# A change to a kernel

A Trainium2 kernel in raw Bass. Each change is traced through the code before it is run; then its result is given, and at the end why.

## The inputs

The reference program's inputs, by name, type and shape:

~~~text
x: float32 [12500, 128]
src: int32 [412500]
dst: int32 [412500]
edge_attr_64: float32 [412500, 64]
edge_weight: float32 [412500]
L0_gnn_W_msg_w: float32 [128, 192]
L0_gnn_W_msg_b: float32 [128]
L0_gnn_W_msg2_w: float32 [128, 128]
L0_gnn_W_msg2_b: float32 [128]
L0_gnn_W_apply_w: float32 [128, 256]
L0_gnn_W_apply_b: float32 [128]
L1_gnn_W_self: float32 [128, 128]
L1_gnn_b_self: float32 [128]
L1_gnn_W_nb: float32 [128, 128]
L1_gnn_b_nb: float32 [128]
L1_gnn_gamma: float32 [128]
L1_gnn_beta: float32 [128]
~~~

## The kernel

This version passes the check below. Parts that the changes do not touch are left out, as marked.

~~~python
import concourse.bass as bass
from concourse import mybir
from contextlib import ExitStack
F32 = mybir.dt.float32
BF16 = mybir.dt.bfloat16
I32 = mybir.dt.int32
ALU = mybir.AluOpType
ACT = mybir.ActivationFunctionType
AX = mybir.AxisListType
ds = bass.ds
P = 128
N = 12500
E = 412500
DE = 64
G = 4
TILES_SB = 32
T = -(-E // (P * TILES_SB)) * TILES_SB
EP = T * P
NG = T // G
NBODY = NG // 8
NPOOL = T // TILES_SB
NTF, NREST = divmod(N, P)
NBATCH = -(-(N + P) // (P * G))
NT = NBATCH * G
NP = NT * P
LEN = EP // P
BIG = 3.4028234e38
LN_EPS = 1e-5
NORM_EPS = 1e-9
FILLS = -(-T // 512)
WS = ["wn", "wa1", "w2", "wa2", "wself", "wnb"]
BS = ["b_msg", "b2", "b_apply", "b_self", "b_nb", "gamma", "beta"]
def gnn(nc, x, edge_t, src_ring, dst_halo, dst_tiles, tile_base, weight_flat, mats, we, rows, out):
    p_table = nc.dram_tensor("p_table", (NP, P), F32, kind="Internal").ap()
    h_table = nc.dram_tensor("h_table", (NP, P), F32, kind="Internal").ap()
    ht_rows = nc.dram_tensor("ht_rows", (NBATCH * P, G * P), F32, kind="Internal").ap()
    self_rows = nc.dram_tensor("self_rows", (NP, P), F32, kind="Internal").ap()
    coef_flat = [nc.dram_tensor(n, (EP,), F32, kind="Internal").ap() for n in ("inv_flat", "alpha_flat")]
    with ExitStack() as ctx:
        def sb(name, shape, dt=F32):
            return ctx.enter_context(nc.sbuf_tensor(name, shape, dt))
        def sem(name):
            return ctx.enter_context(nc.semaphore(name))
# ... lines 44 to 50 left out
        idx = sb("idx", [P, 2, 4 * G], I32)
# ... lines 52 to 59 left out
        onec = sb("onec", [P, 1])
# ... lines 61 to 67 left out
        keep = sb("keep", [P, 4])
# ... lines 69 to 72 left out
        def bias_rows(n):
            return bias3[:, bias_at[n]:bias_at[n] + 1, :].to_broadcast([P, G, P])
        def over4(n):
            return brow[:, BS.index(n):BS.index(n) + 1, :].to_broadcast([P, G, P])
        def four(ap):
            return ap.rearrange("p (t f) -> p t f", f=P)
        def flat(ap):
            return ap.rearrange("p t f -> p (t f)")
        def tiles(ap):
            return [ap[:, t * P:(t + 1) * P] for t in range(G)]
        def batch(c):
            return ds(c * (G * P), G * P)
        def q_rows(c):
            return xq[:, ds(c * G, G), :]
        def q_tile(c, t):
            return flat(xq[:, ds(c * G + t, 1), :])
        def u_tile(c, t):
            return acc[:, ds(c * (G * P) + t * P, P)]
        def of_tile(arr, c, t):
            return arr[:, ds(c * G + t, 1)]
        def scan_arrays(room):
            halo = room[:, 0:LEN + 2].bitcast(I32)
            eq = room[:, 3 * LEN + 2:3 * LEN + 2 + (LEN + 2) // 2].bitcast(BF16)[:, 0:LEN + 1]
            return halo, room[:, 0:LEN], room[:, LEN + 2:2 * LEN + 2], room[:, 2 * LEN + 2:3 * LEN + 2], eq
        cnt_arrays = scan_arrays(acc)
        soft_arrays = scan_arrays(flat(xq[:, :, :]))
        place = [work[:, 512 * n:512 * n + 512] for n in range(10)]
        stage = four(work[:, 10 * 512:])
        wgt = work[:, 10 * 512:10 * 512 + LEN]
# ... lines 102 to 108 left out
        banks = [ctx.enter_context(nc.psum_tensor(f"bank{i}", [P, G * P], F32)) for i in range(8)]
        ps_z, ps_m1t, ps_m2, ps_agg = banks[0:2], banks[2:4], banks[4:6], banks[6:8]
        ps_nb = banks[2:6]
        names = """weights_loaded counts_in_loaded soft_in_loaded tile_arrays_loaded pad_zeroed constants_made
# ... lines 113 to 117 left out
            counts_made z_in_psum z_ready m1t_in_psum m1t_ready m2_in_psum m2_ready onehot0_ready sums0_in_psum sums0_added
            x1_sums_copied x1_in_psum x1_added var1_ready root1_ready normed1_ready h2_ready sums_zeroed1
            h2_turned h2t_ready self_in_psum self_ready
            onehot1_ready sums1_in_psum sums1_added
            squares_ready norms_in_psum norm_root_ready nb_sums_copied nb_in_psum u_ready
            unit_arg_ready unit_root_ready var2_ready root2_ready centred_ready scaled_ready fin_ready""".split()
        S = {n: sem(n) for n in names}
# ... lines 125 to 128 left out
        s_rows = [[sem(f"rows{layer}_gathered_{k}") for k in range(8)] for layer in range(2)]
        s_idx = [S2["idx0_loaded"], S2["idx1_loaded"]]
        block = ctx.enter_context(nc.Block())
        def later(c, lag=1):
            return not isinstance(c, int) or c >= lag
        def each(eng, count, body):
            body(0)
            with eng.Fori(1, count) as c:
                body(c)
        def rounds(eng, body, slots, lag=0):
            for c in range(slots):
                body(c, c, 0)
            with eng.Fori(1, NBATCH // slots) as i:
                for h in range(slots):
                    body(slots * i + h, h, i)
            for c in range(NBATCH // slots * slots, NBATCH + lag):
                body(c, c % slots, c // slots)
        def pairs(eng, body, lag=0):
            rounds(eng, body, 2, lag)
        def used(slots, h):
            return (NBATCH - 1 - h) // slots + 1
        def has(c, lag=0):
            return not isinstance(c, int) or 0 <= c - lag < NBATCH
        def before(c, h, i):
            return c - 1, 1 - h, (i if h else i - 1)
        def bodies(eng, body, between=()):
            between = dict(between)
            body(0)
            at = 1
            for stop in [*sorted(between), NBODY]:
                if stop > at:
                    with eng.Fori(at, stop) as i:
                        body(i)
                at = stop
                if stop in between:
                    between[stop]()
            body(NBODY)
        def live(i, k, lag):
            return not isinstance(i, int) or 0 <= 8 * i + k - lag < NG
        class Order:
            def __init__(self, eng, s):
                self.eng, self.s, self.start, self.n = eng, s, 0, 0
            def link(self, ins):
                self.n += 1
                ins.then_inc(self.s, 1)
                self.eng.wait_ge(self.s, self.start + self.n)
            def rounds(self, body, slots):
                start = self.start + self.n
                def counted(c, h, i):
                    self.start, self.n = start + c, 0
                    body(c, h, i)
                    assert self.n == 1
                rounds(self.eng, counted, slots)
                self.start, self.n = start + NBATCH, 0
        STRIDE = 8
        at_step = [1 + STRIDE * (n + 1) for n in range(11)]
        parts = [0, 24, 48, 72, NTF]
        @block.sync
        def _(sp):
            def tiled(table, t0, t1):
                return table[t0 * P:t1 * P, :].rearrange("(t p) f -> p t f", p=P)
            def table_rows(table, c):
                return table[ds(c * (G * P), G * P), :].rearrange("(t p) f -> p t f", p=P)
# ... lines 192 to 203 left out
            def store_p(c, h, i):
                if has(c):
                    sp.wait_ge(S["ht0_ready"], c + 1)
                    sp.dma_start(ht_rows[ds(c * P, P), :], ht0[h]).then_inc(S2["ht_stored"][h], 16)
                if has(c, 1):
                    c, h, i = before(c, h, i)
                    sp.wait_ge(S["p_ready"], c + 1)
                    sp.dma_start(table_rows(p_table, c), four(p_out[h])).then_inc(S2["p_stored"][h], 16)
            pairs(sp, store_p, lag=1)
            def store_scalars(n):
                sp.wait_ge(S["scalars_ready"], n + 1)
                tot = (cnt_arrays, soft_arrays)[n][3]
                sp.dma_start(coef_flat[n].rearrange("(p l) -> p l", p=P), tot).then_inc(S["scalars_stored"], 16)
            def stage_scalars(n):
                whole = T // P
                sp.wait_ge(S["scalars_stored"], 16 * n + 16)
                sp.dma_start(stage[:, 0:whole, :], coef_flat[n][0:whole * P * P].rearrange("(b t e) -> t b e", t=P, e=P)).then_inc(S["scalars_staged"], 16)
                sp.dma_start(stage[0:T - whole * P, whole, :], coef_flat[n][whole * P * P:EP].rearrange("(t e) -> t e", e=P)).then_inc(S["scalars_staged"], 16)
            def load_idx(layer, half, h, free):
                if free is not None:
                    sp.wait_ge(free, 4 * half - 4)
                sp.dma_start(idx[:, h, :], src_ring[ds(half, 1), :, :].rearrange("a p t -> (a p) t")).then_inc(s_idx[layer][h], 16)
            def loads0(i):
                for h in range(2):
                    half = 2 * i + h
                    if later(i):
                        load_idx(0, half, h, S["z_ready"])
                    for c in range(2):
                        chunk = 2 * half + c
                        if later(chunk, 2):
                            sp.wait_ge(S["z_in_psum"], 2 * chunk - 2)
                        sp.dma_start(ef_ring[0:DE, c * 1024:(c + 1) * 1024],
                                     edge_t[ds(chunk, 1), :, :].rearrange("a p t -> (a p) t")).then_inc(S2["edges_loaded"][c], 16)
            def load_soft():
                sp.wait_ge(S["coef_filled"], FILLS)
                sp.dma_start(soft_arrays[0], dst_halo).then_inc(S["soft_in_loaded"], 16)
                sp.dma_start(wgt, weight_flat.rearrange("(p l) -> p l", p=P)).then_inc(S["soft_in_loaded"], 16)
            def reload_x():
                sp.wait_ge(S["pad_zeroed"], 3)
                for n in range(4):
                    sp.dma_start(xq[:, parts[n]:parts[n + 1], :], tiled(x, parts[n], parts[n + 1])).then_inc(S["x_reloaded"], 16)
                sp.dma_start(xq[0:NREST, NTF, :], x[NTF * P:N, :]).then_inc(S["x_reloaded"], 16)
            for h in range(2):
                load_idx(0, h, h, None)
            store_scalars(0)
            stage_scalars(0)
            sp.wait_ge(S["ring_zeroed"], 1)
            loads0(0)
            at = 1
            for stop, what in ((2, load_soft), (at_step[-1] + 1, lambda: store_scalars(1)), (at_step[-1] + 5, reload_x), (NPOOL, None)):
                with sp.Fori(at, stop) as i:
                    loads0(i)
                at = stop
                if what:
                    what()
            def load_ht(c, h, i):
                if later(c, 4):
                    sp.wait_ge(S["x1_in_psum"], c - 3)
                elif h < 2:
                    sp.wait_ge(S["z_in_psum"], NG)
                else:
                    sp.wait_ge(S["m1t_in_psum"], NG)
                sp.dma_start(ht_in[h], ht_rows[ds(c * P, P), :]).then_inc(S2["ht_loaded"][h], 16)
            rounds(sp, load_ht, 4)
            sp.wait_ge(S["sums0_added"], T)
            stage_scalars(1)
            for h in range(2):
                load_idx(1, h, h, None)
            def store_h2(c, h, i):
                sp.wait_ge(S["h2_ready"], c + 1)
                sp.dma_start(table_rows(h_table, c), four(h2_out[h])).then_inc(S2["h2_stored"][h], 16)
            rounds(sp, store_h2, 4)
            for h in range(4):
                sp.wait_ge(S2["h2_stored"][h], 16 * used(4, h))
            def beside1(c, h, i):
                if has(c):
                    if later(c, 2):
                        sp.wait_ge(S["h2_turned"], c - 1)
                    sp.dma_start(four(h2_in[h]), table_rows(h_table, c)).then_inc(S2["h2_loaded"][h], 16)
                if has(c, 2):
                    sp.wait_ge(S["self_ready"], c - 1)
                    sp.dma_start(table_rows(self_rows, c - 2), four(self_out[h])).then_inc(S2["self_stored"][h], 16)
                if later(c):
                    for half in range(2):
                        load_idx(1, 2 * c + half, half, S["sums1_in_psum"])
            pairs(sp, beside1, lag=2)
            with sp.Fori(NBATCH + 2, NPOOL) as i:
                for h in range(2):
                    load_idx(1, 2 * i + h, h, S["sums1_in_psum"])
            for h in range(2):
                sp.wait_ge(S2["self_stored"][h], 16 * used(2, h))
            def load_self(c, h, i):
                if later(c, 4):
                    sp.wait_ge(S["u_ready"], c - 3)
                sp.dma_start(four(self_in[h]), table_rows(self_rows, c)).then_inc(S2["self_loaded"][h], 16)
            rounds(sp, load_self, 4)
            def store_out(c, h, i):
                sp.wait_ge(S["fin_ready"], c + 1)
                if isinstance(c, int) and (c + 1) * G > NTF:
                    for t in range(c * G, NTF):
                        sp.dma_start(out[t * P:(t + 1) * P, :], four(fin[h])[:, t - c * G, :]).then_inc(S2["out_stored"][h], 16)
                    sp.dma_start(out[NTF * P:N, :], four(fin[h])[0:NREST, NTF - c * G, :]).then_inc(S2["out_stored"][h], 16)
                else:
                    sp.dma_start(table_rows(out, c), four(fin[h])).then_inc(S2["out_stored"][h], 16)
            pairs(sp, store_out)
            extra = NTF - NTF // G * G
            for h in range(2):
                sp.wait_ge(S2["out_stored"][h], 16 * (used(2, h) + (extra if (NBATCH - 1) % 2 == h else 0)))
        @block.gpsimd
        def _(pool):
            pool.memset(xq[:, NTF:NT, :], 0.0).then_inc(S["pad_zeroed"], 1)
            pool.memset(we_sb[:, :], 0.0).then_inc(S["pad_zeroed"], 1)
            pool.memset(ident[:, :], 0.0).then_inc(S["pool_order"], 1)
            pool.iota(iota[:, :], [[1, P]], base=0, channel_multiplier=0,
                      allow_small_or_imprecise_dtypes=True).then_inc(S["constants_made"], 1)
            pool.memset(ones_b[:, :], 1.0).then_inc(S["constants_made"], 1)
            pool.memset(onec[:, :], 1.0).then_inc(S["constants_made"], 1)
            pool.memset(eps[:, :], LN_EPS).then_inc(S["constants_made"], 1)
            pool.memset(zeroc[:, :], 0.0).then_inc(S["constants_made"], 1)
            pool.wait_ge(S["pool_order"], 1)
            pool.affine_select(out=ident[:, :], in_=ident[:, :], compare_op=ALU.not_equal, fill=1.0,
                               base=0, pattern=[[-1, P]], channel_multiplier=1).then_inc(S["constants_made"], 1)
            pool.memset(ef_ring, 0.0).then_inc(S["ring_zeroed"], 1)
            def gather(layer, table, i):
                for h in range(2):
                    pool.wait_ge(s_idx[layer][h], 16 * i + 16)
                    pool.sem_inc(S["pool_turns"], 1)
                    for k in range(4):
                        for j in range(G):
                            pool.indirect_dma_start(
                                out=rows_ring[:, 16 * h + G * k + j, :], out_offset=None, in_=table[:, :],
                                in_offset=bass.IndirectOffsetOnAxis(ap=idx[:, h, G * k + j:G * k + j + 1], axis=0),
                            ).then_inc(s_rows[layer][4 * h + k], 16)
            pool.wait_ge(S["bias_ready"], 1)
            for h in range(2):
                pool.wait_ge(S2["p_stored"][h], 16 * used(2, h))
                pool.wait_ge(S2["ht_stored"][h], 16 * used(2, h))
            each(pool, NPOOL, lambda i: gather(0, p_table, i))
            with pool.Fori(0, NBATCH) as c:
                pool.wait_ge(S["x1_sums_copied"], c + 1)
                pool.sem_inc(S["pool_turns"], 1)
                pool.tensor_copy(acc[:, batch(c)], zeroc[:, :].to_broadcast([P, G * P])).then_inc(S["sums_zeroed1"], 1)
            for h in range(4):
                pool.wait_ge(S2["h2_stored"][h], 16 * used(4, h))
            each(pool, NPOOL, lambda i: gather(1, h_table, i))
            with pool.Fori(0, NBATCH) as c:
                pool.wait_ge(S["centred_ready"], c + 1)
                pool.sem_inc(S["pool_turns"], 1)
                u4 = four(acc[:, batch(c)])
                pool.tensor_tensor(u4, u4, over4("gamma"), ALU.mult).then_inc(S["scaled_ready"], 1)
        @block.scalar
        def _(act):
# ... lines 356 to 372 left out
            def fill(n):
                for q in range(FILLS):
                    act.wait_ge(S["scalars_turned"], n * FILLS + q + 1)
                    width = min(512, T - 512 * q)
                    act.activation(coef[:, 512 * q:512 * q + width], ps_m1t[q % 2][:, 0:width], ACT.Copy).then_inc(S["coef_filled"], 1)
# ... lines 378 to 382 left out
            act.wait_ge(S["scalars_stored"], 16)
            act.activation(acc[:, at0:at1], zeroc[:, :].to_broadcast([P, at1 - at0]), ACT.Copy).then_inc(S["sums_zeroed0"], 1)
            fill(0)
            def layer0(i):
# ... lines 387 to 397 left out
                            act.wait_ge(S["sums0_in_psum"], g - 1)
                        act.activation(m2_sb[slot], ps_m2[slot][:, :], ACT.Relu).then_inc(S["m2_ready"], 1)
            def exponentials():
                act.wait_ge(S["less_max_ready"], 1)
                act.activation(wgt, wgt, ACT.Exp).then_inc(S["exp_ready"], 1)
            bodies(act, layer0, {at_step[4]: exponentials})
            def copy_sums(copied, read):
                def body(c, h, i):
                    if later(c, 2):
                        act.wait_ge(read, c - 1)
                    act.activation(sums_in[h], acc[:, batch(c)], ACT.Copy).then_inc(copied, 1)
                pairs(act, body)
            act.wait_ge(S["z_in_psum"], NG)
            act.wait_ge(S["sums0_added"], T)
            copy_sums(S["x1_sums_copied"], S["x1_in_psum"])
# ... lines 413 to 415 left out
            def table_h2(c, h, i):
                act.wait_ge(S["normed1_ready"], c + 1)
                if later(c, 4):
                    act.wait_ge(S2["h2_stored"][h], 16 * i)
                act.activation(h2_out[h], normed1[h % 2], ACT.Relu).then_inc(S["h2_ready"], 1)
            rounds(act, table_h2, 4)
            def self_part(c, h, i):
                act.wait_ge(S["h2_turned"], c + 1)
                if later(c, 2):
                    act.wait_ge(S["self_in_psum"], c - 1)
                act.activation(h2t[h], ps_m1t[h][:, :], ACT.Copy).then_inc(S["h2t_ready"], 1)
                act.wait_ge(S["self_in_psum"], c + 1)
                if later(c, 2):
                    act.wait_ge(S2["self_stored"][h], 16 * i)
                act.activation(self_out[h], ps_m2[h][:, :], ACT.Copy).then_inc(S["self_ready"], 1)
            pairs(act, self_part)
            act.wait_ge(S["sums1_added"], T)
            def norms(c, h, i):
                if later(c, 4):
                    act.wait_ge(S["norms_in_psum"], c - 3)
                act.activation(squares[h], acc[:, batch(c)], ACT.Square).then_inc(S["squares_ready"], 1)
# ... lines 437 to 445 left out
        def _(dve):
            order = Order(dve, S["vector_order"])
            link = order.link
            def row_stats(src, c):
                dve.sem_inc(S["vector_turns"], 1)
                for t in range(G):
                    ins = dve.bn_stats(flat(stat6[:, ds(c * G + t, 1), :]), src(c, t))
                return ins
            def mean_and_var():
                me, se, mo, so = (stat6[:, :, n] for n in (1, 2, 4, 5))
                link(dve.tensor_tensor(mean[:, :], me, mo, ALU.subtract))
                link(dve.tensor_tensor(mean[:, :], mean[:, :], mean[:, :], ALU.mult))
                link(dve.scalar_tensor_tensor(var[:, :], mean[:, :], P / 4.0, se, ALU.mult, ALU.add))
                link(dve.tensor_tensor(var[:, :], var[:, :], so, ALU.add))
                link(dve.tensor_scalar(var[:, :], var[:, :], 1.0 / P, None, ALU.mult))
                link(dve.tensor_tensor(mean[:, :], me, mo, ALU.add))
                link(dve.tensor_scalar(mean[:, :], mean[:, :], 0.5, None, ALU.mult))
            def normalise(dst, src, c, scale):
                for t in range(G):
                    ins = dve.tensor_scalar(dst(t), src(c, t), of_tile(mean, c, t), of_tile(scale, c, t), ALU.subtract, ALU.mult)
                return ins
            link(dve.memset(rowk[:, :], 0.0))
            dve.wait_ge(S["constants_made"], 6)
            carries = [0]
            def scan(dst, mask, data, op0, op1, initial, back):
                way = slice(None, None, -1) if back else slice(None)
                link(dve.tensor_tensor_scan(dst[:, way], mask[:, way], data[:, way], initial, op0, op1))
            def carried_scan(dst, mask, data, op0, op1, initial, back):
                scan(dst, mask, data, op0, op1, initial, back)
                carries[0] += 1
                n = carries[0]
                end = dst[:, 0:1] if back else dst[:, LEN - 1:LEN]
                link(dve.tensor_copy(keep[:, 2:3], end))
                dve.sem_inc(S["ends_ready"], 1)
                dve.wait_ge(S["ends_turned"], n)
                link(dve.tensor_copy(rowk[0:1, 0:2 * P], ps_z[0][0:1, 0:2 * P]))
                dve.sem_inc(S["ends_read"], 1)
                ends, flags = rowk[0:1, 0:P], rowk[0:1, P:2 * P]
                if op0 == ALU.min:
                    link(dve.tensor_scalar(flags, flags, 2.0, -1.0, ALU.mult, ALU.add))
                    link(dve.tensor_scalar(flags, flags, BIG, None, ALU.mult))
                if back:
                    link(dve.tensor_tensor_scan(rowk[0:1, 3 * P:4 * P - 1][:, ::-1], flags[:, 1:P][:, ::-1], ends[:, 1:P][:, ::-1], initial, op0, op1))
                else:
                    link(dve.tensor_tensor_scan(rowk[0:1, 2 * P + 1:3 * P], flags[:, 0:P - 1], ends[:, 0:P - 1], initial, op0, op1))
                dve.sem_inc(S["carry_ready"], 1)
                dve.wait_ge(S["carry_turned"], n)
                link(dve.tensor_copy(keep[:, 3:4], ps_z[1][:, 0:1]))
                dve.sem_inc(S["carry_read"], 1)
                scan(dst, mask, data, op0, op1, keep[:, 3:4], back)
            def equalities(arrays):
                halo, _, _, _, eq = arrays
                link(dve.tensor_tensor(eq, halo[:, 1:LEN + 2], halo[:, 0:LEN + 1], ALU.is_equal))
            def forward(arrays, mask, data, op0, op1, initial):
                carried_scan(arrays[2], mask, data, op0, op1, initial, False)
            def back_over(arrays):
                _, _, fwd, tot, eq = arrays
                same_after = eq[:, 1:LEN + 1]
                link(dve.scalar_tensor_tensor(fwd, same_after, 0.0, fwd, ALU.is_equal, ALU.mult))
                carried_scan(tot, same_after, fwd, ALU.mult, ALU.add, 0.0, True)
            link(dve.memset(keep[:, :], 0.0))
            dve.wait_ge(S["counts_in_loaded"], 16)
            equalities(cnt_arrays)
            cnt_eq = cnt_arrays[4]
            link(dve.tensor_reduce(keep[:, 0:1], cnt_eq[:, 0:LEN], AX.X, ALU.min))
            link(dve.tensor_reduce(keep[:, 1:2], cnt_eq[:, 1:LEN + 1], AX.X, ALU.min))
            forward(cnt_arrays, cnt_eq[:, 0:LEN], onec[:, :].to_broadcast([P, LEN]), ALU.mult, ALU.add, 0.0)
            back_over(cnt_arrays)
            dve.sem_inc(S["counts_made"], 1)
            for n in range(4):
                dve.wait_ge(s_x[n], 16 if n < 3 else 32)
                with dve.Fori(parts[n] // (3 * G), parts[n + 1] // (3 * G)) as c:
                    for third in range(3):
# ... lines 519 to 537 left out
            def norm0(c, h, i):
                if later(c, 2):
                    dve.wait_ge(S["normed0_turned"], c - 1)
                normalise(lambda t: normed0[h][:, t, :], q_tile, c, sc_a).then_inc(S["normed0_ready"], 1)
            pairs(dve, norm0)
            dve.reciprocal(cnt_arrays[3], cnt_arrays[3]).then_inc(S["scalars_ready"], 1)
            dve.wait_ge(S["tile_arrays_loaded"], 48)
            dve.tensor_tensor(dloc[:, :], dloc[:, :].bitcast(I32), coef[:, :].bitcast(I32), ALU.subtract).then_inc(S["dloc_ready"], 1)
            _, lim, fwd, tot, eq = soft_arrays
            same_before = eq[:, 0:LEN]
            def limits():
                dve.wait_ge(S["soft_in_loaded"], 32)
                equalities(soft_arrays)
                link(dve.tensor_scalar(lim, same_before, 2.0, -1.0, ALU.mult, ALU.add))
                link(dve.tensor_scalar(lim, lim, BIG, None, ALU.mult))
            def less_max():
                dve.tensor_tensor(wgt, wgt, tot, ALU.subtract).then_inc(S["less_max_ready"], 1)
            def forward_sums():
                dve.wait_ge(S["exp_ready"], 1)
                forward(soft_arrays, same_before, wgt, ALU.mult, ALU.add, 0.0)
            def invert(n):
                part = tot[:, n * LEN // 4:(n + 1) * LEN // 4]
                link(dve.reciprocal(part, part))
                if n == 3:
                    dve.tensor_tensor(tot, tot, wgt, ALU.mult).then_inc(S["scalars_ready"], 1)
            def clear_last_tiles():
                dve.wait_ge(S["scalars_stored"], 32)
                dve.memset(xq[:, NTF:NT, :], 0.0).then_inc(S["pad_zeroed"], 1)
            steps = [limits,
                     lambda: forward(soft_arrays, lim, wgt, ALU.min, ALU.max, -BIG),
                     lambda: back_over(soft_arrays),
                     less_max,
                     lambda: None,
                     forward_sums,
                     lambda: back_over(soft_arrays),
                     lambda: invert(0), lambda: invert(1), lambda: invert(2), lambda: invert(3)]
            def bases(group):
                _, at = nc.values_load_multi_w_load_instructions(
                    base[0:1, ds(G * group, G)], engines=[mybir.EngineType.DVE], min_val=0, max_val=N,
                    skip_runtime_bounds_check_because="destinations are nodes or N")
                return at
            def sums_and_onehots(i, k, lag_sum, lag_hot, in_psum, added, hot):
# ... lines 580 to 584 left out
                for j in range(G):
                    if adds:
                        if later(gs * G + j):
                            dve.wait_ge(added, gs * G + j)
                        win = acc[:, ds(at[j], P)]
                        dve.tensor_tensor(win, win, ps_agg[k % 2][:, j * P:(j + 1) * P], ALU.add).then_inc(added, 1)
                    if hots:
                        t = gh * G + j
# ... lines 593 to 596 left out
            def layer0(i):
                for k in range(8):
                    g, slot = 8 * i + k, k % 2
                    if live(i, k, 0):
                        dve.wait_ge(S["z_in_psum"], g + 1)
                        dve.wait_ge(s_rows[0][k], 64 * i + 64)
                        if later(g, 2):
                            dve.wait_ge(S["m1t_in_psum"], g - 1)
                        dve.tensor_tensor(four(z_sb[slot]), four(ps_z[slot][:, :]),
                                          rows_ring[:, G * k:G * k + G, :], ALU.add).then_inc(S["z_ready"], 1)
                    sums_and_onehots(i, k, 4, 2, S["sums0_in_psum"], S["sums0_added"], S["onehot0_ready"])
# ... lines 608 to 611 left out
            def x1(c, h, i):
                dve.wait_ge(S["x1_in_psum"], c + 1)
                ins = dve.tensor_tensor(q_rows(c), q_rows(c), four(ps_z[h][:, :]), ALU.add)
                link(ins)
                dve.sem_inc(S["x1_added"], 1)
                row_stats(q_tile, c)
# ... lines 618 to 623 left out
            def norm1(c, h, i):
                if later(c, 2):
                    dve.wait_ge(S["h2_ready"], c - 1)
                normalise(lambda t: four(normed1[h])[:, t, :], q_tile, c, sc_a).then_inc(S["normed1_ready"], 1)
            pairs(dve, norm1)
            def layer1(i):
                for k in range(8):
                    sums_and_onehots(i, k, 2, 0, S["sums1_in_psum"], S["sums1_added"], S["onehot1_ready"])
# ... lines 632 to 634 left out
            def beside1(i):
                layer1(i)
                dve.tensor_tensor(q_rows(i), q_rows(i), over4("beta"), ALU.add)
            each(dve, NBATCH, beside1)
            with dve.Fori(NBATCH, NBODY) as i:
                layer1(i)
            layer1(NBODY)
            dve.wait_ge(S["norm_root_ready"], 1)
            link(dve.tensor_scalar(sc_a[:, :], sc_a[:, :], NORM_EPS, None, ALU.add))
            link(dve.reciprocal(sc_a[:, :], sc_a[:, :]))
            def u_rows(c, h, i):
                if has(c):
                    dve.wait_ge(S["nb_in_psum"], c + 1)
                    dve.wait_ge(S2["self_loaded"][h], 16 * i + 16)
                for t in range(G) if has(c) else ():
                    ins = dve.scalar_tensor_tensor(u_tile(c, t), ps_nb[h][:, t * P:(t + 1) * P], of_tile(sc_a, c, t),
                                                   four(self_in[h])[:, t, :], ALU.mult, ALU.add)
                if has(c):
                    ins.then_inc(S["u_ready"], 1)
                if has(c, 1):
                    dve.wait_ge(S["u_ready"], c)
                    row_stats(u_tile, c - 1)
# ... lines 657 to 671 left out
            def last(c, h, i):
                if has(c):
                    normalise(lambda t: u_tile(c, t), u_tile, c, sc_a).then_inc(S["centred_ready"], 1)
                if has(c, 2):
                    dve.wait_ge(S["scaled_ready"], c - 1)
                    if later(c, 4):
                        dve.wait_ge(S2["out_stored"][h], 16 * (i - 1))
                    dve.tensor_tensor(four(fin[h]), four(acc[:, batch(c - 2)]), q_rows(c - 2), ALU.add).then_inc(S["fin_ready"], 1)
# ... lines 680 to 689 left out
        def _(pe):
            def turn(dst, src):
                for d, s in zip(tiles(dst), src):
                    ins = pe.transpose(d, s, ident[:, :])
                return ins
            def products(dst, pairs_of, bias=None):
                if bias is not None:
                    pe.matmul(four(dst), ones_b[:, :], bias_rows(bias), start=True, stop=False)
                for t in range(G):
                    for n, (left, right) in enumerate(pairs_of):
                        ins = pe.matmul(tiles(dst)[t], left[t], right[t] if isinstance(right, list) else right,
                                        start=bias is None and n == 0,
                                        stop=n == len(pairs_of) - 1 and (bias is None or t == G - 1))
                return ins
            def carry(n, back, groups):
                if groups:
                    pe.wait_ge(S["z_ready"], groups)
                pe.wait_ge(S["ends_ready"], n)
                pe.matmul(ps_z[0][0:1, 0:P], keep[:, 2:3], ident[:, :], start=True, stop=True)
                pe.matmul(ps_z[0][0:1, P:2 * P], keep[:, back:back + 1], ident[:, :], start=True, stop=True).then_inc(S["ends_turned"], 1)
                pe.wait_ge(S["carry_ready"], n)
                at = (3 if back else 2) * P
                pe.matmul(ps_z[1][:, 0:1], rowk[0:1, at:at + P], onec[0:1, 0:1], start=True, stop=True).then_inc(S["carry_turned"], 1)
                pe.wait_ge(S["ends_read"], n)
                pe.wait_ge(S["carry_read"], n)
# ... lines 715 to 719 left out
            def table_p(c, h, i):
                if has(c):
                    pe.wait_ge(S["normed0_ready"], c + 1)
                    if later(c, 2):
                        pe.wait_ge(S["ht0_ready"], c - 1)
                    turn(ps_z[h][:, :], [normed0[h][:, t, :] for t in range(G)]).then_inc(S["normed0_turned"], 1)
                if has(c, 1):
                    c, h, i = before(c, h, i)
                    pe.wait_ge(S["ht0_ready"], c + 1)
                    if later(c, 2):
                        pe.wait_ge(S["p_ready"], c - 1)
                    products(ps_m1t[h][:, :], [(tiles(ht0[h]), w["wn"])], "b_msg").then_inc(S["p_in_psum"], 1)
            pairs(pe, table_p, lag=1)
            def fill(n):
                pe.wait_ge(S["scalars_staged"], 32 * n + 32)
                for q in range(FILLS):
                    if n * FILLS + q > 1:
                        pe.wait_ge(S["coef_filled"], n * FILLS + q - 1)
                    for j in range(4 * q, min(4 * q + 4, T // P + 1)):
                        h = min(P, T - j * P)
                        ins = pe.transpose(ps_m1t[q % 2][:, (j % 4) * P:(j % 4) * P + h], stage[0:h, j, :], ident[0:h, 0:h])
                    ins.then_inc(S["scalars_turned"], 1)
# ... lines 742 to 775 left out
            def x1(c, h, i):
                pe.wait_ge(S2["ht_loaded"][h], 16 * i + 16)
                pe.wait_ge(S["x1_sums_copied"], c + 1)
                if later(c, 2):
                    pe.wait_ge(S["x1_added"], c - 1)
                products(ps_z[h % 2][:, :], [(tiles(ht_in[h]), w["wa1"]), (tiles(sums_in[h % 2]), w["wa2"])], "b_apply").then_inc(S["x1_in_psum"], 1)
# ... lines 782 to 784 left out
            def layer1(i):
                for k in range(8):
                    if live(i, k, 0):
                        g, slot = 8 * i + k, k % 2
                        pe.wait_ge(s_rows[1][k], 64 * i + 64)
                        pe.wait_ge(S["onehot1_ready"], g + 1)
                        if later(g, 2):
                            pe.wait_ge(S["sums1_added"], 4 * g - 4)
                        products(ps_agg[slot][:, :], [([rows_ring[:, G * k + j, :] for j in range(G)], tiles(onehot[:, slot, :]))]).then_inc(S["sums1_in_psum"], 1)
            def beside1(c, h, i):
                pe.wait_ge(S2["h2_loaded"][h], 16 * i + 16)
                if later(c, 2):
                    pe.wait_ge(S["h2t_ready"], c - 1)
                turn(ps_m1t[h][:, :], tiles(h2_in[h])).then_inc(S["h2_turned"], 1)
                layer1(c)
                pe.wait_ge(S["h2t_ready"], c + 1)
                if later(c, 2):
                    pe.wait_ge(S["self_ready"], c - 1)
                products(ps_m2[h][:, :], [(tiles(h2t[h]), w["wself"])], "b_sn").then_inc(S["self_in_psum"], 1)
            pairs(pe, beside1)
            with pe.Fori(NBATCH, NBODY) as i:
                layer1(i)
            def norms(c, h, i):
                pe.wait_ge(S["squares_ready"], c + 1)
                for t in range(G):
                    ins = pe.matmul(ps_z[0][:, ds(c * G + t, 1)], squares[h][:, t * P:(t + 1) * P], onec[:, :], start=True, stop=True)
                ins.then_inc(S["norms_in_psum"], 1)
            rounds(pe, norms, 4)
            def neighbours(c, h, i):
                pe.wait_ge(S["nb_sums_copied"], c + 1)
                if later(c, 4):
                    pe.wait_ge(S["u_ready"], c - 3)
                products(ps_nb[h][:, :], [(tiles(sums_in[h % 2]), w["wnb"])]).then_inc(S["nb_in_psum"], 1)
            rounds(pe, neighbours, 4)
_ARGS = ["x", "edge_t", "src_ring", "dst_halo", "dst_tiles", "tile_base", "weight_flat", "mats", "we", "rows"]
def kernel(x, src, dst, edge_attr_64, edge_weight, L0_gnn_W_msg_w, L0_gnn_W_msg_b, L0_gnn_W_msg2_w, L0_gnn_W_msg2_b,
# ... lines 821 to 826 left out
    pad = EP - E
    dst_pad = np.pad(np.asarray(dst), (0, pad), constant_values=N)
    src_pad = np.pad(np.asarray(src), (0, pad))
# ... lines 830 to 832 left out
    arrays = {
        "x": c(x),
        "edge_t": c(edges.reshape(EP // 1024, 1024, DE).transpose(0, 2, 1)),
        "src_ring": c(src_pad.reshape(T // 16, 16, P).transpose(0, 2, 1)),
        "dst_halo": np.stack([ends[p * LEN:p * LEN + LEN + 2] for p in range(P)]),
        "dst_tiles": c(dst_pad.reshape(T, P).T),
        "tile_base": c(dst_pad.reshape(T, P)[:, 0]),
# ... lines 840 to 847 left out
    ins = [nc.dram_tensor(f"in_{n}", arrays[n].shape, mybir.dt.from_np(arrays[n].dtype), kind="ExternalInput").ap() for n in _ARGS]
    out = nc.dram_tensor("rows_out", (N, P), F32, kind="ExternalOutput").ap()
# ... lines 850 to 853 left out
~~~

## The check

Each version is built for the chip and then run in the instruction-level simulator with its race detector on. The run must end, and the outputs must be finite and agree with the reference within bounds. A version can fail by a data race, a semaphore race, a deadlock, NaN or inf, wrong values, a read of memory that it has not written, or a refusal by the build. The simulator fills memory that was never written with NaN and refuses most reads of bytes that still belong to an earlier tile. The race detector takes semaphore waits and drains, with what follows from them, as order. Queue order serves between TensorE's matmuls and transposes, except in the row-tile case below; on another engine it does not order a compute instruction's write after an earlier compute instruction's read, whatever the distance. It also counts as data races, when nothing orders them, two engines on one PSUM bank and 32-partition quadrant, reads included; two matmuls from different row tiles of one tiling mode into one bank and quadrant; and two Pool instructions in which different Q7 cores both read or both write the same 16 partitions, the cores being counted from each operand's start partition. A wait on an engine's compute instruction covers its earlier compute instructions. Most reads of SBUF or PSUM bytes last written under another tensor's name are refused, padding included.

## Change 1, to the kernel above

~~~diff
--- before.py
+++ after.py
@@ -13,17 +13,17 @@
 E = 412500
 DE = 64
 G = 4
-TILES_SB = 32
-T = -(-E // (P * TILES_SB)) * TILES_SB
+T = -(-E // (P * G)) * G
 EP = T * P
 NG = T // G
 NBODY = NG // 8
-NPOOL = T // TILES_SB
+NPOOL = -(-NG // 8)
 NTF, NREST = divmod(N, P)
 NBATCH = -(-(N + P) // (P * G))
 NT = NBATCH * G
 NP = NT * P
 LEN = EP // P
+PARTS = 8
 BIG = 3.4028234e38
 LN_EPS = 1e-5
 NORM_EPS = 1e-9
@@ -118,7 +118,7 @@
             counts_made z_in_psum z_ready m1t_in_psum m1t_ready m2_in_psum m2_ready onehot0_ready sums0_in_psum sums0_added
             x1_sums_copied x1_in_psum x1_added var1_ready root1_ready normed1_ready h2_ready sums_zeroed1
             h2_turned h2t_ready self_in_psum self_ready
-            onehot1_ready sums1_in_psum sums1_added
+            onehot1_ready sums1_in_psum sums1_added idx0_read idx1_read
             squares_ready norms_in_psum norm_root_ready nb_sums_copied nb_in_psum u_ready
             unit_arg_ready unit_root_ready var2_ready root2_ready centred_ready scaled_ready fin_ready""".split()
         S = {n: sem(n) for n in names}
@@ -162,7 +162,8 @@
                 at = stop
                 if stop in between:
                     between[stop]()
-            body(NBODY)
+            for i in range(NBODY, NPOOL + 1):
+                body(i)
         def live(i, k, lag):
             return not isinstance(i, int) or 0 <= 8 * i + k - lag < NG
         class Order:
@@ -211,7 +212,7 @@
                     sp.dma_start(table_rows(p_table, c), four(p_out[h])).then_inc(S2["p_stored"][h], 16)
             pairs(sp, store_p, lag=1)
             def store_scalars(n):
-                sp.wait_ge(S["scalars_ready"], n + 1)
+                sp.wait_ge(S["scalars_ready"], 1 + 2 * PARTS * n)
                 tot = (cnt_arrays, soft_arrays)[n][3]
                 sp.dma_start(coef_flat[n].rearrange("(p l) -> p l", p=P), tot).then_inc(S["scalars_stored"], 16)
             def stage_scalars(n):
@@ -219,17 +220,19 @@
                 sp.wait_ge(S["scalars_stored"], 16 * n + 16)
                 sp.dma_start(stage[:, 0:whole, :], coef_flat[n][0:whole * P * P].rearrange("(b t e) -> t b e", t=P, e=P)).then_inc(S["scalars_staged"], 16)
                 sp.dma_start(stage[0:T - whole * P, whole, :], coef_flat[n][whole * P * P:EP].rearrange("(t e) -> t e", e=P)).then_inc(S["scalars_staged"], 16)
-            def load_idx(layer, half, h, free):
-                if free is not None:
-                    sp.wait_ge(free, 4 * half - 4)
+            def load_idx(layer, half, h, read):
+                if read is not None:
+                    sp.wait_ge(read, half - 1)
                 sp.dma_start(idx[:, h, :], src_ring[ds(half, 1), :, :].rearrange("a p t -> (a p) t")).then_inc(s_idx[layer][h], 16)
             def loads0(i):
                 for h in range(2):
                     half = 2 * i + h
                     if later(i):
-                        load_idx(0, half, h, S["z_ready"])
+                        load_idx(0, half, h, S["idx0_read"])
                     for c in range(2):
                         chunk = 2 * half + c
+                        if isinstance(i, int) and 2 * chunk >= NG:
+                            continue
                         if later(chunk, 2):
                             sp.wait_ge(S["z_in_psum"], 2 * chunk - 2)
                         sp.dma_start(ef_ring[0:DE, c * 1024:(c + 1) * 1024],
@@ -250,12 +253,11 @@
             sp.wait_ge(S["ring_zeroed"], 1)
             loads0(0)
             at = 1
-            for stop, what in ((2, load_soft), (at_step[-1] + 1, lambda: store_scalars(1)), (at_step[-1] + 5, reload_x), (NPOOL, None)):
+            for stop, what in ((2, load_soft), (at_step[-1] + 1, lambda: store_scalars(1)), (at_step[-1] + 5, reload_x), (NBODY, lambda: loads0(NBODY))):
                 with sp.Fori(at, stop) as i:
                     loads0(i)
                 at = stop
-                if what:
-                    what()
+                what()
             def load_ht(c, h, i):
                 if later(c, 4):
                     sp.wait_ge(S["x1_in_psum"], c - 3)
@@ -285,11 +287,11 @@
                     sp.dma_start(table_rows(self_rows, c - 2), four(self_out[h])).then_inc(S2["self_stored"][h], 16)
                 if later(c):
                     for half in range(2):
-                        load_idx(1, 2 * c + half, half, S["sums1_in_psum"])
+                        load_idx(1, 2 * c + half, half, S["idx1_read"])
             pairs(sp, beside1, lag=2)
             with sp.Fori(NBATCH + 2, NPOOL) as i:
                 for h in range(2):
-                    load_idx(1, 2 * i + h, h, S["sums1_in_psum"])
+                    load_idx(1, 2 * i + h, h, S["idx1_read"])
             for h in range(2):
                 sp.wait_ge(S2["self_stored"][h], 16 * used(2, h))
             def load_self(c, h, i):
@@ -325,27 +327,37 @@
                                base=0, pattern=[[-1, P]], channel_multiplier=1).then_inc(S["constants_made"], 1)
             pool.memset(ef_ring, 0.0).then_inc(S["ring_zeroed"], 1)
             def gather(layer, table, i):
+                used = (S["z_ready"], S["sums1_in_psum"])[layer]
+                read = (S["idx0_read"], S["idx1_read"])[layer]
                 for h in range(2):
                     pool.wait_ge(s_idx[layer][h], 16 * i + 16)
-                    pool.sem_inc(S["pool_turns"], 1)
                     for k in range(4):
+                        if later(i):
+                            pool.wait_ge(used, 8 * i + 4 * h + k - 7)
+                        if k == 0 or later(i):
+                            pool.sem_inc(S["pool_turns"], 1)
+                        if not live(i, 4 * h + k, 0):
+                            break
                         for j in range(G):
                             pool.indirect_dma_start(
                                 out=rows_ring[:, 16 * h + G * k + j, :], out_offset=None, in_=table[:, :],
                                 in_offset=bass.IndirectOffsetOnAxis(ap=idx[:, h, G * k + j:G * k + j + 1], axis=0),
+                                **({"engine_sem": read} if (k, j) == (3, G - 1) else {}),
                             ).then_inc(s_rows[layer][4 * h + k], 16)
             pool.wait_ge(S["bias_ready"], 1)
             for h in range(2):
                 pool.wait_ge(S2["p_stored"][h], 16 * used(2, h))
                 pool.wait_ge(S2["ht_stored"][h], 16 * used(2, h))
-            each(pool, NPOOL, lambda i: gather(0, p_table, i))
+            each(pool, NBODY, lambda i: gather(0, p_table, i))
+            gather(0, p_table, NBODY)
             with pool.Fori(0, NBATCH) as c:
                 pool.wait_ge(S["x1_sums_copied"], c + 1)
                 pool.sem_inc(S["pool_turns"], 1)
                 pool.tensor_copy(acc[:, batch(c)], zeroc[:, :].to_broadcast([P, G * P])).then_inc(S["sums_zeroed1"], 1)
             for h in range(4):
                 pool.wait_ge(S2["h2_stored"][h], 16 * used(4, h))
-            each(pool, NPOOL, lambda i: gather(1, h_table, i))
+            each(pool, NBODY, lambda i: gather(1, h_table, i))
+            gather(1, h_table, NBODY)
             with pool.Fori(0, NBATCH) as c:
                 pool.wait_ge(S["centred_ready"], c + 1)
                 pool.sem_inc(S["pool_turns"], 1)
@@ -398,7 +410,7 @@
                             act.wait_ge(S["sums0_in_psum"], g - 1)
                         act.activation(m2_sb[slot], ps_m2[slot][:, :], ACT.Relu).then_inc(S["m2_ready"], 1)
             def exponentials():
-                act.wait_ge(S["less_max_ready"], 1)
+                act.wait_ge(S["less_max_ready"], PARTS)
                 act.activation(wgt, wgt, ACT.Exp).then_inc(S["exp_ready"], 1)
             bodies(act, layer0, {at_step[4]: exponentials})
             def copy_sums(copied, read):
@@ -467,11 +479,15 @@
             link(dve.memset(rowk[:, :], 0.0))
             dve.wait_ge(S["constants_made"], 6)
             carries = [0]
-            def scan(dst, mask, data, op0, op1, initial, back):
+            def cuts(n):
+                return [(i * LEN // n, (i + 1) * LEN // n) for i in range(n)]
+            def scan(dst, mask, data, op0, op1, initial, back, n):
                 way = slice(None, None, -1) if back else slice(None)
-                link(dve.tensor_tensor_scan(dst[:, way], mask[:, way], data[:, way], initial, op0, op1))
-            def carried_scan(dst, mask, data, op0, op1, initial, back):
-                scan(dst, mask, data, op0, op1, initial, back)
+                for a, z in cuts(n)[way]:
+                    link(dve.tensor_tensor_scan(dst[:, a:z][:, way], mask[:, a:z][:, way], data[:, a:z][:, way], initial, op0, op1))
+                    initial = dst[:, a:a + 1] if back else dst[:, z - 1:z]
+            def carried_scan(dst, mask, data, op0, op1, initial, back, n):
+                scan(dst, mask, data, op0, op1, initial, back, n)
                 carries[0] += 1
                 n = carries[0]
                 end = dst[:, 0:1] if back else dst[:, LEN - 1:LEN]
@@ -492,25 +508,28 @@
                 dve.wait_ge(S["carry_turned"], n)
                 link(dve.tensor_copy(keep[:, 3:4], ps_z[1][:, 0:1]))
                 dve.sem_inc(S["carry_read"], 1)
-                scan(dst, mask, data, op0, op1, keep[:, 3:4], back)
-            def equalities(arrays):
+                scan(dst, mask, data, op0, op1, keep[:, 3:4], back, n)
+            def equalities(arrays, n):
                 halo, _, _, _, eq = arrays
-                link(dve.tensor_tensor(eq, halo[:, 1:LEN + 2], halo[:, 0:LEN + 1], ALU.is_equal))
-            def forward(arrays, mask, data, op0, op1, initial):
-                carried_scan(arrays[2], mask, data, op0, op1, initial, False)
-            def back_over(arrays):
+                for a, z in cuts(n):
+                    z += z == LEN
+                    link(dve.tensor_tensor(eq[:, a:z], halo[:, a + 1:z + 1], halo[:, a:z], ALU.is_equal))
+            def forward(arrays, mask, data, op0, op1, initial, n):
+                carried_scan(arrays[2], mask, data, op0, op1, initial, False, n)
+            def back_over(arrays, n):
                 _, _, fwd, tot, eq = arrays
                 same_after = eq[:, 1:LEN + 1]
-                link(dve.scalar_tensor_tensor(fwd, same_after, 0.0, fwd, ALU.is_equal, ALU.mult))
-                carried_scan(tot, same_after, fwd, ALU.mult, ALU.add, 0.0, True)
+                for a, z in cuts(n):
+                    link(dve.scalar_tensor_tensor(fwd[:, a:z], same_after[:, a:z], 0.0, fwd[:, a:z], ALU.is_equal, ALU.mult))
+                carried_scan(tot, same_after, fwd, ALU.mult, ALU.add, 0.0, True, n)
             link(dve.memset(keep[:, :], 0.0))
             dve.wait_ge(S["counts_in_loaded"], 16)
-            equalities(cnt_arrays)
+            equalities(cnt_arrays, 1)
             cnt_eq = cnt_arrays[4]
             link(dve.tensor_reduce(keep[:, 0:1], cnt_eq[:, 0:LEN], AX.X, ALU.min))
             link(dve.tensor_reduce(keep[:, 1:2], cnt_eq[:, 1:LEN + 1], AX.X, ALU.min))
-            forward(cnt_arrays, cnt_eq[:, 0:LEN], onec[:, :].to_broadcast([P, LEN]), ALU.mult, ALU.add, 0.0)
-            back_over(cnt_arrays)
+            forward(cnt_arrays, cnt_eq[:, 0:LEN], onec[:, :].to_broadcast([P, LEN]), ALU.mult, ALU.add, 0.0, 1)
+            back_over(cnt_arrays, 1)
             dve.sem_inc(S["counts_made"], 1)
             for n in range(4):
                 dve.wait_ge(s_x[n], 16 if n < 3 else 32)
@@ -547,29 +566,30 @@
             same_before = eq[:, 0:LEN]
             def limits():
                 dve.wait_ge(S["soft_in_loaded"], 32)
-                equalities(soft_arrays)
-                link(dve.tensor_scalar(lim, same_before, 2.0, -1.0, ALU.mult, ALU.add))
-                link(dve.tensor_scalar(lim, lim, BIG, None, ALU.mult))
+                equalities(soft_arrays, PARTS)
+                for a, z in cuts(PARTS):
+                    link(dve.tensor_scalar(lim[:, a:z], same_before[:, a:z], 2.0, -1.0, ALU.mult, ALU.add))
+                    link(dve.tensor_scalar(lim[:, a:z], lim[:, a:z], BIG, None, ALU.mult))
             def less_max():
-                dve.tensor_tensor(wgt, wgt, tot, ALU.subtract).then_inc(S["less_max_ready"], 1)
+                for a, z in cuts(PARTS):
+                    dve.tensor_tensor(wgt[:, a:z], wgt[:, a:z], tot[:, a:z], ALU.subtract).then_inc(S["less_max_ready"], 1)
             def forward_sums():
                 dve.wait_ge(S["exp_ready"], 1)
-                forward(soft_arrays, same_before, wgt, ALU.mult, ALU.add, 0.0)
+                forward(soft_arrays, same_before, wgt, ALU.mult, ALU.add, 0.0, PARTS)
             def invert(n):
-                part = tot[:, n * LEN // 4:(n + 1) * LEN // 4]
-                link(dve.reciprocal(part, part))
-                if n == 3:
-                    dve.tensor_tensor(tot, tot, wgt, ALU.mult).then_inc(S["scalars_ready"], 1)
+                for a, z in cuts(2 * PARTS)[n * PARTS // 2:(n + 1) * PARTS // 2]:
+                    link(dve.reciprocal(tot[:, a:z], tot[:, a:z]))
+                    dve.tensor_tensor(tot[:, a:z], tot[:, a:z], wgt[:, a:z], ALU.mult).then_inc(S["scalars_ready"], 1)
             def clear_last_tiles():
                 dve.wait_ge(S["scalars_stored"], 32)
                 dve.memset(xq[:, NTF:NT, :], 0.0).then_inc(S["pad_zeroed"], 1)
             steps = [limits,
-                     lambda: forward(soft_arrays, lim, wgt, ALU.min, ALU.max, -BIG),
-                     lambda: back_over(soft_arrays),
+                     lambda: forward(soft_arrays, lim, wgt, ALU.min, ALU.max, -BIG, PARTS),
+                     lambda: back_over(soft_arrays, PARTS),
                      less_max,
                      lambda: None,
                      forward_sums,
-                     lambda: back_over(soft_arrays),
+                     lambda: back_over(soft_arrays, PARTS),
                      lambda: invert(0), lambda: invert(1), lambda: invert(2), lambda: invert(3)]
             def bases(group):
                 _, at = nc.values_load_multi_w_load_instructions(
@@ -638,7 +658,8 @@
             each(dve, NBATCH, beside1)
             with dve.Fori(NBATCH, NBODY) as i:
                 layer1(i)
-            layer1(NBODY)
+            for i in range(NBODY, NPOOL + 1):
+                layer1(i)
             dve.wait_ge(S["norm_root_ready"], 1)
             link(dve.tensor_scalar(sc_a[:, :], sc_a[:, :], NORM_EPS, None, ALU.add))
             link(dve.reciprocal(sc_a[:, :], sc_a[:, :]))
@@ -804,6 +825,7 @@
             pairs(pe, beside1)
             with pe.Fori(NBATCH, NBODY) as i:
                 layer1(i)
+            layer1(NBODY)
             def norms(c, h, i):
                 pe.wait_ge(S["squares_ready"], c + 1)
                 for t in range(G):
@@ -833,7 +855,7 @@
     arrays = {
         "x": c(x),
         "edge_t": c(edges.reshape(EP // 1024, 1024, DE).transpose(0, 2, 1)),
-        "src_ring": c(src_pad.reshape(T // 16, 16, P).transpose(0, 2, 1)),
+        "src_ring": c(np.pad(src_pad, (0, NPOOL * 32 * P - EP)).reshape(NPOOL * 2, 16, P).transpose(0, 2, 1)),
         "dst_halo": np.stack([ends[p * LEN:p * LEN + LEN + 2] for p in range(P)]),
         "dst_tiles": c(dst_pad.reshape(T, P).T),
         "tile_base": c(dst_pad.reshape(T, P)[:, 0]),
~~~

### Trace

1. Hunks in order.
- `T` goes from 3232 to 3224, so `NG` = 806, `NBODY` = 100, `NPOOL` = 101, `LEN` = 3224, `EP` = 412672; `PARTS` = 8 is new.
- New semaphores `idx0_read`, `idx1_read`.
- `bodies` ends with bodies 100 and 101.
- `store_scalars(1)` waits for `scalars_ready` 17.
- `load_idx` waits `read >= half - 1`; `loads0` skips dead chunks; `loads0(100)` is static; layer-1 index loads use `idx1_read`.
- `gather` waits on `z_ready` or `sums1_in_psum` per group, breaks at dead groups, and raises `read` through `engine_sem`.
- `exponentials` waits for `less_max_ready` 8.
- `scan`, `carried_scan`, `equalities`, `back_over`, `limits`, `less_max`, `invert` work in cuts.
- DVE and PE gain tail calls of `layer1`.
- `src_ring` is padded to 202 halves.

Partly left out: `kernel`, `layer0`, `sums_and_onehots`, `table_p`, PE's layer 0.

2. Shapes. `edges.reshape(EP // 1024, 1024, DE)`: 412672 / 1024 = 403 exactly. `loads0(100)` has chunks 400 to 403; chunk 403 has `2 * chunk` = 806 >= `NG` and is skipped, so the last index is 402. `src_ring` has 202 rows and the largest `half` is 201. `stage_scalars`: `whole` = 25, remainder 24 rows; `FILLS` = 7 as before; PE `fill` at j = 25 has h = 24, and ACT's last width is 3224 - 3072 = 152 = 128 + 24. All shrink or match.

3. The name `n` in `carried_scan`. After the first `scan(..., back, n)` the line `n = carries[0]` overwrites the parameter, so the second `scan(..., keep[:, 3:4], back, n)` cuts by the carry number, not by 1 or 8. The carried scans are two for counts and four for the softmax, so n runs 1 to 6. Does a different cut count change values? `cuts(3)` gives (0,1074), (1074,2149), (2149,3224): contiguous, complete. Each piece starts from `dst[:, z - 1:z]` going forward, or from `dst[:, a:a + 1]` going back with `cuts(n)[way]` reversed. That element is the running state of the piece before, in fp32, written by an instruction that `link` waits on. The waits `ends_turned >= n` and `carry_turned >= n` still use the carry number. The shadowing alters only the piece count.

4. Is the new `initial` a legal operand? It is a `[P, 1]` fp32 SBUF pointer starting at partition 0, like `mask` and `data`, so the start partitions agree as the Trainium skill's page "VectorE: DVE Perf Modes" says the back end requires of `tensor_tensor_scan`. It lies outside the slice the piece writes.

5. `equalities`: the last cut has `z` raised to 3225, writing `eq[:, a:3225]` from `halo[:, a + 1:3226]`; `halo` is 3226 wide, `eq` 3225. For soft arrays `lim` aliases `halo`; all eight equality pieces are linked before the first `lim` write. Cuts are multiples of 403; a bf16 start at an odd element is 2-byte aligned, which the Trainium skill's page "SBUF — State Buffer" gives as the requirement. `same_after` already starts at element 1.

6. `less_max` and `invert`. Eight disjoint subtractions each add 1 to `less_max_ready`; ACT waits for 8, the full count. `invert(n)` takes four of sixteen cuts, 16 increments, plus 1 from the count reciprocal: 17 = `1 + 2 * PARTS * 1`. Each multiply reads `tot[:, a:z]` after the linked reciprocal of that slice; the next reciprocal touches a disjoint slice. `store_scalars(0)` waits for 1. Can the sixteen later increments meet that wait instead? They come from the same engine, in steps behind `limits`, which waits on `soft_in_loaded`, issued by SP after `store_scalars(0)`. That wait is therefore passed first.

7. `rows_ring` reuse. Slot s = 4h + k of trip i holds group 8i + s; the previous tenant is group 8i + s - 8, finished when `used` reaches 8i + s - 7, exactly the new wait. Trip 1, s = 0: waits 1. Trip 50, s = 7: waits 400, group 399's add. Trip 100: s = 5 waits 798; s = 6 waits 799 <= 806, then `live(100, 6, 0)` fails (806) and the loop breaks. DVE waits `s_rows[0][k] >= 64 * i + 64`, 6464 for k <= 5 in trip 100, supplied by 101 × 4 × 16. The wait `64 * i + 64` precedes the `z_ready` increment, which precedes the next gathers on that semaphore, so counts are not mixed.

8. `idx` reuse. `read` rises once per half, at (k, j) = (3, 3). The load of half 2 (slot 0) waits for 1, half 0's mark; half 201 waits for 200, the mark of half 199. Half 200 gives mark 201; half 201 breaks at k = 2 and gives none, and nothing waits for it. Does the mark cover the other fifteen gathers' reads of `idx`? It is an engine-side increment on the last Pool instruction of the half, and the check states that a wait on an engine's compute instruction covers its earlier compute instructions. What `engine_sem` lowers to is not printed, and the Trainium skill does not say.

9. `s_idx` ordering. Pool waits `16 * i + 16` on slot h; the next increment of that semaphore is the load of half + 2, which waits for the mark Pool raises after that wait. One DMA per semaphore is in flight.

10. Layer change. `load_idx(1, h, h, None)` overwrites `idx[:, 1, :]` without a mark from half 201. SP first waits `sums0_added >= T`; tile 3223's add descends from group 805's `z_ready`, which waited on `s_rows[0][5]`, and earlier groups waited on theirs. The gathers had completed. The first layer-1 gathers follow the `h2_stored` waits, far behind `z_ready` 806. At the end, the final layer-1 index load is awaited by Pool in trip 100.

11. Cycles. SP in `loads0(i)` waits for mark `half - 1`, needing Pool's half − 2, which needs `z_ready` up to 4·half − 12; those groups' edge chunks were issued two halves or more earlier. The old wait was `z_ready >= 4 * half - 4`, stricter. In `beside1`, c = 1 waits `idx1_read` 1 and 2 from trip 0, which has no `used` wait. At c, Pool's trip c − 1 needs `sums1_in_psum` up to 8c − 8, from PE `layer1(c - 2)`, needing `h2_loaded` of batch c − 2, already issued. No cycle appears.

12. Tails. With lag 4, group 805 falls at 8i + k = 809, body 101, k = 1; `range(NBODY, NPOOL + 1)` covers 100 and 101. With lag 2 in layer 1 it is 807, body 100; `layer1(101)` has nothing live. PE's `layer1(100)` does groups 800 to 805, total 806; its wait `sums1_added >= 4 * g - 4` peaks at 3216 <= 3224. The dynamic loops bounded by `NBODY` stop at i = 99, group 799, all live. PE's layer 0 is unprinted; the diff leaves it, and `bodies` is the shared helper that now supplies the tail.

13. Removed waits: SP's waits on `z_ready` and `sums1_in_psum`. They guarded `idx` (now step 8) and, through `s_idx`, `rows_ring` (now step 7). `ef_ring` keeps `z_in_psum >= 2 * chunk - 2`. Buffers sharing bytes with `ef_ring` are ordered by waits that did not change.

14. Weighing. No printed line yields a certain fault: the overwritten `n` is harmless, and counts 8, 17, 806 and 3224 all match. The riskiest new access is SP's write to `idx[:, h, :]` after Pool's gathers read it, closed by `sp.wait_ge(read, half - 1)` with the `engine_sem` mark; the remaining risk lies in how that keyword is treated and in the unprinted tails. The forecast is a pass.

Verdict before the run: it passes the check (chance of passing: 66 in 100).

### Result

The version failed with a data race.

~~~text
RaceCondition: Single-core race (core 0)
WRITE(idx) without proper synchronization with prior op READ(idx) that updates rows0_gathered_2 to 16, but this WRITE only waited on rows0_gathered_2 >= 0. The current op is SDMA packets on HWDGE queue of SP (qSPDynamicHW) engines 0,1,2,3,4,5,6,7,8,9,10,11,12,13,14,15 (#67 on engine 0).
Prior Instruction I-810 :  PL DMACopy out=[dt.float32@rows_ring_set+1024:[[4096, 128], [1, 128]]] in=[dt.float32@p_table_set:[[128, 12800], [1, 128]], dt.int32@idx_set+8:[[32, 128], [1, 1]], R[Pool_last_index_808]] queue=qPoolDynamic mode=Copy oob_is_err=True cce_op=AluOpType.bypass single_packet=False ant_dge_precooked=False  update:S[rows0_gathered_2]+=16
Current Instruction I-144 :  SP DMACopy wait:S[idx0_read]>=1 out=[dt.int32@idx_set:[[32, 128], [1, 16]]] in=[dt.int32@in_src_ring_set+4096:[[16, 128], [1, 16]]] queue=qSPDynamicHW mode=Copy oob_is_err=True cce_op=AluOpType.bypass single_packet=False ant_dge_precooked=True  update:S[idx0_loaded_0]+=16
~~~

## Trying a fix

Step 8 looked at this access and wrongly closed it. The SP load of half 2 waited for `idx0_read` 1. The prior op is the gather that reads `idx` at +8 and writes `rows_ring` at +1024, so h = 0, k = 2, j = 0; it signals `rows0_gathered_2`. The changed `load_idx` waits only for the `engine_sem` mark of the gather at (3, 3). The message shows that this mark does not cover the earlier gather's read. The removed wait, `z_ready` 4, had covered it through DVE's waits on `s_rows`. A repair must order every index read of the half before the load. Waiting for the four `s_rows` semaphores does so without waiting for DVE or PE. Layer 1 has the same slip through `idx1_read`, so the shared helper mends both.

~~~diff
--- before.py
+++ after.py
@@ -119,5 +119,5 @@
             x1_sums_copied x1_in_psum x1_added var1_ready root1_ready normed1_ready h2_ready sums_zeroed1
             h2_turned h2t_ready self_in_psum self_ready
-            onehot1_ready sums1_in_psum sums1_added idx0_read idx1_read
+            onehot1_ready sums1_in_psum sums1_added
             squares_ready norms_in_psum norm_root_ready nb_sums_copied nb_in_psum u_ready
             unit_arg_ready unit_root_ready var2_ready root2_ready centred_ready scaled_ready fin_ready""".split()
@@ -221,7 +221,8 @@
                 sp.dma_start(stage[:, 0:whole, :], coef_flat[n][0:whole * P * P].rearrange("(b t e) -> t b e", t=P, e=P)).then_inc(S["scalars_staged"], 16)
                 sp.dma_start(stage[0:T - whole * P, whole, :], coef_flat[n][whole * P * P:EP].rearrange("(t e) -> t e", e=P)).then_inc(S["scalars_staged"], 16)
-            def load_idx(layer, half, h, read):
-                if read is not None:
-                    sp.wait_ge(read, half - 1)
+            def load_idx(layer, half, h, reused):
+                if reused:
+                    for k in range(4):
+                        sp.wait_ge(s_rows[layer][4 * h + k], 32 * half - 32 * h)
                 sp.dma_start(idx[:, h, :], src_ring[ds(half, 1), :, :].rearrange("a p t -> (a p) t")).then_inc(s_idx[layer][h], 16)
             def loads0(i):
@@ -229,5 +230,5 @@
                     half = 2 * i + h
                     if later(i):
-                        load_idx(0, half, h, S["idx0_read"])
+                        load_idx(0, half, h, True)
                     for c in range(2):
                         chunk = 2 * half + c
@@ -288,9 +289,9 @@
                 if later(c):
                     for half in range(2):
-                        load_idx(1, 2 * c + half, half, S["idx1_read"])
+                        load_idx(1, 2 * c + half, half, True)
             pairs(sp, beside1, lag=2)
             with sp.Fori(NBATCH + 2, NPOOL) as i:
                 for h in range(2):
-                    load_idx(1, 2 * i + h, h, S["idx1_read"])
+                    load_idx(1, 2 * i + h, h, True)
             for h in range(2):
                 sp.wait_ge(S2["self_stored"][h], 16 * used(2, h))
@@ -329,5 +330,4 @@
             def gather(layer, table, i):
                 used = (S["z_ready"], S["sums1_in_psum"])[layer]
-                read = (S["idx0_read"], S["idx1_read"])[layer]
                 for h in range(2):
                     pool.wait_ge(s_idx[layer][h], 16 * i + 16)
@@ -343,5 +343,4 @@
                                 out=rows_ring[:, 16 * h + G * k + j, :], out_offset=None, in_=table[:, :],
                                 in_offset=bass.IndirectOffsetOnAxis(ap=idx[:, h, G * k + j:G * k + j + 1], axis=0),
-                                **({"engine_sem": read} if (k, j) == (3, G - 1) else {}),
                             ).then_inc(s_rows[layer][4 * h + k], 16)
             pool.wait_ge(S["bias_ready"], 1)
~~~

With half = 2i + h, the wait is 64i, exactly the four gathers of each group through trip i - 1. The next increments follow the new index load, so counts cannot mix. Half 201 waits for 6400, which slots 6 and 7 reach in trip 99. The older gathers need only earlier index loads and earlier groups, so no cycle appears. A fault in the tails, or an order that the removed `z_ready` wait supplied to unprinted lines, remains possible. Chance of passing: 84 in 100.

The patched version passed the check.

The run confirms that the access in the message, a layer 0 access, is now ordered, and it reports no such race in layer 1; the patched version was not run on a chip. The patch cures the fault. It gives up the early release: a load now waits until the gathered rows have landed. The cause's "without waiting for DVE or PE" holds only for what the load itself names: the gathers after trip 0 wait on `used`, which those engines raise.

## Why change 1 failed

The rule comes from the message: a gather's read of `idx` belongs to the DMA and counts as done through that gather's completion semaphore, so issue order behind a marked gather does not carry it. The Trainium skill's page "DMA: Bandwidth & Descriptors" says that nothing orders DMAs across the engines, and that the order a kernel author has is the completion semaphore. On a chip (not run), an early overwrite could make a gather fetch wrong rows.

The trace in hindsight. Step 8 asked "Does the mark cover the other fifteen gathers' reads of `idx`?" and answered that "a wait on an engine's compute instruction covers its earlier compute instructions", while the check's sentence speaks of an engine's compute instruction and its earlier compute instructions. It assumed that queued DMAs count as such earlier instructions, while admitting that what `engine_sem` lowers to is not printed. The printed code showed the gap: each gather reports completion on `s_rows[layer][4 * h + k]`, and in no trip does a completion wait stand between all the gathers of a half and its mark: trip 0 has no wait on `used`, and the later waits on `used` reach only groups of the trip before. Step 10 used the completion chain correctly at the layer change.

Step 13's "`idx` (now step 8)" and step 14's "No printed line yields a certain fault" and "closed by `sp.wait_ge(read, half - 1)`" fail for the same reason. The counts in steps 2, 6, 7 and 12 hold. The patched version leaves the overwritten `n` of step 3 as it was, and passes with it.

To carry over. When a change replaces the wait before an index buffer of indirect DMAs is overwritten, check that the new wait descends from the full completion count of every gather that reads the slot. A mark on the last gather alone did not order the earlier ones here.
